# A change to a kernel

A Trainium2 kernel in raw Bass. Each change is traced through the code before it is run; then its result is given, and at the end why.

## The inputs

From the reference program:

~~~python
kernel_name = 'mk_gnn_resnorm_d2_gnn_r8_e5a633'
~~~

The reference program's inputs, by name, type and shape:

~~~text
x: float32 [6250, 256]
src: int32 [100000]
dst: int32 [100000]
L0_gnn_weight: float32 [512, 256]
L0_gnn_bias: float32 [256]
L1_gnn_W_gc: float32 [256, 256]
L1_gnn_b_gc: float32 [256]
L1_gnn_W_res: float32 [256, 256]
L1_gnn_b_res: float32 [256]
L1_gnn_Wg: float32 [256, 64]
L1_gnn_bg: float32 [64]
L1_gnn_w1: float32 [64, 256, 512]
L1_gnn_b1: float32 [64, 512]
L1_gnn_w2: float32 [64, 512, 256]
L1_gnn_b2: float32 [64, 256]
L1_gnn_gamma: float32 [256]
L1_gnn_beta: float32 [256]
~~~

## The kernel

This version passes the check below. Parts that the changes do not touch are left out, as marked.

~~~python
from contextlib import ExitStack
import concourse.bass as bass
from concourse import mybir
F32 = mybir.dt.float32
BF16 = mybir.dt.bfloat16
I32 = mybir.dt.int32
I16 = mybir.dt.int16
U8 = mybir.dt.uint8
F16 = mybir.dt.float16
U32 = mybir.dt.uint32
ALU = mybir.AluOpType
ACT = mybir.ActivationFunctionType
AX = mybir.AxisListType.X
P = 128
QUAD = 4
ROW = QUAD * P
WIN = 128
SUB = 32
GROUP = 8
WINS = GROUP // QUAD
SPAN = 16
PANELS = P // SPAN
SPLIT = 25
TABS = 3
PANEL_TILES = ((8, 9), (4, 21), (2, 74))
GROUP_PANELS = (((1, 1, 6),) * 7 + ((1, 3, 4),) * 2 + ((0, 4, 4),) * 2,
                ((1, 1, 6),) * 9 + ((0, 2, 6), (0, 4, 4)) * 2)
# ... lines 28 to 33 stand in the diff
CAP = 1024
BANK_ROWS = 2
NORM_BANKS = 2
RING = 8
AHEAD = 2
PAIR_SLOTS = 4
OVER = 1 << 20
def ds(start, size):
    return slice(start, start + size) if isinstance(start, int) else bass.ds(start, size)
def wait_count(eng, sem, count):
    if not isinstance(count, int) or count > 0:
        eng.wait_ge(sem, count)
def dense_plan(group_panels):
    first, tile = [], 0
    for m, n in PANEL_TILES:
        first.append(tile)
        tile += m * n
    groups, used = [], [0, 0, 0]
    for counts in group_panels:
        units, slot = [], 0
        for kind, n in enumerate(counts):
            m = PANEL_TILES[kind][0]
            for _ in range(0, n, max(1, QUAD // m)):
                for u in range(max(1, m // QUAD)):
                    t = first[kind] + m * used[kind] + QUAD * u
                    if m >= QUAD:
                        parts = [(slot, 0, QUAD, u == 0, u == m // QUAD - 1)]
                    else:
                        parts = [(slot + k, m * k, m, True, True) for k in range(QUAD // m)]
                    units.append((t, parts))
# ... lines 64 to 79 left out
def gnn_kernel(nc, x, src, dst, w0, bias0, w_gc, b_gc, w_res, b_res, w_gate, b_gate,
# ... lines 81 to 83 left out
    NE, _, H = w1.shape
# ... lines 85 to 91 left out
    assert IT == NT and NT % 2 == 1 and NT % SEVEN == 0 and D == 2 * P and NE <= P
# ... lines 93 to 95 left out
    ST = [(ET - n) // GROUP for n in TD]
# ... lines 97 to 107 left out
    for L in range(2):
        W = WINDOW[L]
        at = [[] for _ in range(ST[L])]
        slices = [(0, 0, 0)] * ST[L]
        for w, units in enumerate(groups[L]):
            for u, unit in enumerate(units):
                at[W * w + u * W // len(units)].append((w,) + unit)
            for k in range(W):
                slices[W * (w + 1) + k] = (w, SLICES * k // W, SLICES * (k + 1) // W)
        units_at.append(at)
        slices_at.append(slices)
        first_unit.append([sum(len(units) for units in at[:st]) for st in range(ST[L])])
        first_panel.append([sum(last for units in at[:st] for unit in units for _, _, _, _, last in unit[2])
# ... lines 121 to 168 left out
    SLOTS = NE * CAP
    MAXBLK = NE + ASSIGN // P
# ... lines 171 to 176 left out
    with ExitStack() as ctx:
# ... lines 178 to 182 left out
        X = sb("X", [P, NT, D], F32)
# ... lines 184 to 200 left out
        wg_s = sb("wg_s", [P, DC, NE], F32)
# ... lines 202 to 206 left out
        bg_s = sb("bg_s", [P, NE], F32)
# ... lines 208 to 217 left out
        banks = [ctx.enter_context(nc.psum_tensor(f"bank{i}", [P, 512], F32)) for i in range(8)]
# ... lines 219 to 255 left out
        at = [0]
        def carve(flat, n, pattern=None, dt=F32, **dims):
            a = flat[:, at[0]:at[0] + n]
            at[0] += n
# ... lines 260 to 270 left out
        assert at[0] <= 2 * GROUP * D
# ... lines 272 to 277 left out
        assert at[0] <= 2 * GROUP * D - PAIR
# ... lines 279 to 282 left out
        at[0] = 4 * D + 2 * D
        G = SEVEN
        logit = carve(gflat, G * NE, "p (t e) -> p t e", t=G)
        top8 = carve(gflat, 8 * G, "p (t e) -> p t e", t=G)
        top8i = carve(gflat, 8 * G, "p (t e) -> p t e", t=G, dt=U32)
        top2f = carve(gflat, 2 * G)
        both = carve(gflat, G * NE // 2, "p (t e) -> p t e", t=G, dt=BF16)
        before = carve(gflat, NE // 2, dt=BF16)
        both_sum = carve(gflat, NE)
        rank = carve(gflat, 2 * G)
        slotf = carve(gflat, 2 * G)
        overf = carve(gflat, 2 * G)
        slot_s = carve(gflat, 4 * G, "p (b t k) -> p b t k", b=2, t=G, dt=I32)
        ids_s = carve(gflat, 4 * G, "p (b t k) -> p b t k", b=2, t=G, dt=I32)
        pick = oh_lo[:, :, :, :, :].rearrange("p a s t n -> p (a s t n)").bitcast(F32)[:, 0:2 * G * NE] \
            .rearrange("p (t k e) -> p t k e", t=G, k=2)
        prod = sums_work[:, 0:2 * G * NE].rearrange("p (t k e) -> p t k e", t=G, k=2)
        ids_t = idx_t[:, 0:2 * NT].rearrange("p (t k) -> p t k", k=2)
        vals_t = code_t[:, 0:2 * NT].rearrange("p (t k) -> p t k", k=2)
        iota_e = carve(gflat, NE)
        upper = carve(gflat, P // 2, dt=BF16)
        upto = carve(gflat, NE)
# ... lines 305 to 308 left out
        ones_b = carve(gflat, P // 2, dt=BF16)
        assert at[0] <= 2 * GROUP * D
        at[0] = 0
# ... lines 312 to 324 left out
        assert at[0] <= DC * ACCW
# ... lines 326 to 330 left out
        at[0] = GROUP * D
# ... lines 332 to 411 left out
        x2T_ready = sem("x2T_ready")
        logit_mm = sem("logit_mm")
        both_ready = sem("both_ready")
        rank_mm = sem("rank_mm")
        slots_ready = sem("slots_ready")
        route_step = sem("route_step")
# ... lines 418 to 451 left out
        def spaced_wait(eng, s, count):
            if isinstance(count, int):
                wait_count(eng, s, count)
            else:
                eng.wait_ge(s, count)
                eng.sem_inc(spacer, 1)
        def parts(tiles):
            if isinstance(tiles[-1], int) and tiles[-1] == NT - 1:
# ... lines 460 to 471 left out
        def bcast(vec, n=P):
            return vec.rearrange("(a n) -> a n", a=1).to_broadcast([n, vec.shape[0]])
        def load_w2(eng, e, b, cond=None):
            eng.dma_start(w2_s[:, b, :, :], w2[ds(e, 1), :, :].rearrange(
                "a (c p) d -> p (a c) d", p=P), cond=cond).then_inc(w2_full[b], 16)
            eng.dma_start(b2_s[:, b, :], b2[ds(e, 1), :].to_broadcast([P, D]), cond=cond
                         ).then_inc(w2_full[b], 16)
        def weights_of(eng, blk):
            e = eng.value_load(blk_e[0:1, ds(blk, 1)], min_val=0, max_val=NE - 1)
# ... lines 481 to 483 left out
        def _(sp):
# ... lines 485 to 505 left out
            sp.dma_start(bg_s[:, :], bcast(b_gate)).then_inc(weights_in, 16)
# ... lines 507 to 563 left out
            for b in range(2):
                e = sp.value_load(blk_e[0:1, b:b + 1], min_val=0, max_val=NE - 1)
# ... lines 566 to 581 left out
            with sp.Fori(0, pairs) as j:
                for b in range(2):
                    blk = 2 * j + b
                    spaced_wait(sp, gid_step, 3 * (blk + 3))
                    load_ids(blk + 4, b)
                    e, fresh = weights_of(sp, blk + 3)
                    spaced_wait(sp, mm1_done, HC * (blk + 2))
                    load_w1(e, 1 - b, fresh)
            for b in range(2):
                spaced_wait(sp, yo_stored[b], 16 * pairs)
                spaced_wait(sp, bid_full[b], 16 * (pairs + 2))
                spaced_wait(sp, w1_full[b], 32 * (pairs + 2 - b))
                spaced_wait(sp, w2_full[b], 32 * (pairs + 1))
                spaced_wait(sp, xg_full[b], 16 * (pairs + 2 - b))
# ... lines 596 to 607 left out
        def _(pool):
# ... lines 609 to 625 left out
            def layer(L, table):
                for t in range(ET - TD[L]):
                    half, k = t // GROUP % 2, t % GROUP
                    if k % 2 == 0:
                        wait_count(pool, pairs_done, (GROUP * STEP0[L] + t) // 2 - GROUP + 1)
                    pool.indirect_dma_start(
                        out=gath[:, half, k, :], out_offset=None, in_=table,
                        in_offset=bass.IndirectOffsetOnAxis(ap=idx_t[:, TD[L] + t:TD[L] + t + 1], axis=0),
                    ).then_inc(gath_full[half * GROUP + k], 16)
            def far_gathers(L, table):
                pool.wait_ge(acc_step, acc_final[L])
                beyond = pool.value_load(flag_s[0:1, 0:1], min_val=0, max_val=ET * P)
                with pool.If(beyond > 0):
                    pool.iota(iota_far, pattern=[[1, FARW]], base=0, channel_multiplier=0,
                              allow_small_or_imprecise_dtypes=True).then_inc(far_const, 1)
                    with pool.Fori(0, ET) as t:
                        spaced_wait(pool, far_taken[L], t + 1)
                        pool.indirect_dma_start(
                            out=far_rows, out_offset=None, in_=table,
                            in_offset=bass.IndirectOffsetOnAxis(ap=far_idx, axis=0)).then_inc(far_gath[L], 16)
            pool.wait_ge(idx_ready, 1)
            layer(0, x[:, :])
            far_gathers(0, x[:, :])
            def stage(_, tiles):
                if len(tiles) == 2:
                    spaced_wait(pool, sums_mm, tiles[1] - 1)
                    pool.tensor_copy(sums_s[:, 1, :, :], acc[:, :, ds(P * tiles[1], P)]).then_inc(sums_staged[1], 1)
            pool.wait_ge(sums_final, 1)
            in_pairs(pool, NT, stage)
            for k in range(4):
                pool.wait_ge(h_stored[k], 16 * (NG7 if k < 3 else 1))
            layer(1, h_d)
            far_gathers(1, h_d)
            pool.wait_ge(sums_final, 2)
            pool.iota(ids_t, pattern=[[P, NT], [N, 2]], base=0, channel_multiplier=1).then_inc(route_const, 1)
            pool.iota(iota_e, pattern=[[1, NE]], base=0, channel_multiplier=0,
                      allow_small_or_imprecise_dtypes=True).then_inc(route_const, 1)
            pool.iota(iota_b, pattern=[[1, BL]], base=0, channel_multiplier=0,
                      allow_small_or_imprecise_dtypes=True).then_inc(route_const, 1)
            pool.memset(before, 0.0).then_inc(route_const, 1)
            pool.memset(both, 0.0).then_inc(route_const, 1)
            pool.memset(upper, 1.0).then_inc(route_const, 1)
            pool.memset(ones_b, 1.0).then_inc(route_const, 1)
            pool.memset(upto, 1.0).then_inc(route_const, 1)
            pool.wait_ge(route_const, 8)
            pool.affine_select(out=upper, in_=upper, compare_op=ALU.is_gt, fill=0.0, base=0,
                               pattern=[[1, P]], channel_multiplier=-1).then_inc(route_const, 1)
            pool.affine_select(out=upto, in_=upto, compare_op=ALU.is_ge, fill=0.0, base=0,
# ... lines 674 to 681 stand in the diff
                                out=slot_d, in_=ids_s[0:rows, b, t, k:k + 1], in_offset=None,
                                out_offset=bass.IndirectOffsetOnAxis(ap=slot_s[0:rows, b, t, k:k + 1], axis=0),
                                bounds_check=SLOTS - 1, oob_is_err=False).then_inc(slots_stored[b], 16)
            in_pairs(pool, NG7, store_slots)
            pool.wait_ge(blocks_ready, 1)
            pool.wait_ge(x2_stored, 16 * NT)
            pairs = pool.value_load(blk_n[0:1, 0:1], min_val=2, max_val=(BL - 8) // 2)
            pool.wait_ge(y_cleared, 16 * NT)
            def gather_rows(blk, b):
                spaced_wait(pool, gid_step, 3 * (blk + 1))
                pool.indirect_dma_start(
                    out=xg_s[:, b, :], out_offset=None, in_=x2_d,
                    in_offset=bass.IndirectOffsetOnAxis(ap=gid_s[:, b:b + 1], axis=0)).then_inc(xg_full[b], 16)
            for b in range(2):
                gather_rows(b, b)
            pool.wait_ge(xg_turned, 1)
            gather_rows(2, 0)
            def blocks(j):
                for b in range(2):
                    blk = 2 * j + b
                    spaced_wait(pool, xg_turned, blk + 2)
                    gather_rows(blk + 3, 1 - b)
                    spaced_wait(pool, yo_ready, blk + 1)
                    pool.indirect_dma_start(
                        out=y_d, in_=yo_s[:, b, :], in_offset=None,
                        out_offset=bass.IndirectOffsetOnAxis(ap=bids_s[:, b:b + 1], axis=0),
                        bounds_check=ASSIGN - 1, oob_is_err=False).then_inc(yo_stored[b], 16)
            with pool.Fori(0, pairs) as j:
                blocks(j)
        @block.scalar
        def _(act):
# ... lines 713 to 759 left out
            def clear_sums(cols):
                n = cols.stop - cols.start if isinstance(cols, slice) else 2 * P
                return act.activation(acc[:, :, cols], small[:, 12:13].unsqueeze(2).to_broadcast([P, DC, n]), ACT.Copy)
            act.wait_ge(fill_set, 2)
            clear_sums(slice(0, ACCW)).then_inc(acc_step, 1)
# ... lines 765 to 768 left out
            for st in range(ST[0]):
                if st < NT:
                    act.dma_start(y_d[2 * P * st:2 * P * (st + 1), :].rearrange("(p r) d -> p r d", p=P),
                                  zero_s[:, :].unsqueeze(1).to_broadcast([P, 2, D])).then_inc(y_cleared, 16)
# ... lines 773 to 788 left out
            def stage_first(i):
                spaced_wait(act, sums_mm, i - 1)
                act.activation(sums_s[:, 0, :, :], acc[:, :, ds(P * i, P)], ACT.Copy
                               ).then_inc(sums_staged[0], 1)
            def square(_, tiles):
                if len(tiles) == 2:
                    stage_first(tiles[0] + 2)
                for b, i in enumerate(tiles):
                    spaced_wait(act, squares, i - 1)
                    spaced_wait(act, sums_used, i + 1)
# ... lines 799 to 802 left out
                else:
                    clear_sums(slice(P * tiles[0], ACCW)).then_inc(acc_step, 1)
            def squares_of(s, groups):
# ... lines 806 to 808 left out
                spaced_wait(act, squares, 2 * G * s + n)
# ... lines 810 to 829 left out
            def stage_sums(tiles):
                for b, i in enumerate(tiles):
                    spaced_wait(act, sums_mm, NT + i - 1)
                    act.activation(sums_s[:, b, :, :], acc[:, :, ds(P * i, P)], ACT.Copy
                                   ).then_inc(sums_staged[b], 1)
            def keep_x2(tiles):
# ... lines 836 to 839 left out
                for b, i in enumerate(tiles):
                    spaced_wait(act, x2_ready, i + 1)
# ... lines 842 to 844 left out
                stage_sums([i for i in ahead if not isinstance(i, int) or i < NT])
# ... lines 846 to 855 left out
            act.activation(vals_t[:, :, 1:2], vals_t[:, :, 1:2], ACT.Exp).then_inc(sqrt_done, 1)
# ... lines 857 to 869 left out
            def hidden(j):
                for b in range(2):
# ... lines 872 to 874 left out
                    spaced_wait(act, yo_ready, blk + 1)
# ... lines 876 to 918 left out
        def _(pe):
# ... lines 920 to 948 left out
            def sums(L, st):
                g = STEP0[L] + st
                half = st % 2
                pe.wait_ge(onehot_ready, g + 1)
                wait_count(pe, part_ready, g)
                for k in range(GROUP):
                    q, t = k // QUAD, k % QUAD
                    pe.wait_ge(gath_full[half * GROUP + k], 16 * (g // 2 + 1))
                    last = pe.matmul(PARTB[SUB * t:SUB * (t + 1), q * D:(q + 1) * D], onehot[:, half, k, :],
                                     gath[:, half, k, :], start=True, stop=True)
# ... lines 959 to 984 left out
            def dense(L, st, a, b):
                w, lo, hi = slices_at[L][st]
                for j in range(max(a, lo), min(b, hi)):
# ... lines 988 to 1000 left out
            def build(L, n, p, e, part):
                _, offset, tiles, first, last_part = part
# ... lines 1003 to 1029 left out
            def step(L, st):
                e = hist_first[st] if L == 0 else HU + first_unit[1][st]
                if L == 0:
                    pe.wait_ge(hist_ready, e + 1)
                    degrees(e, st)
                    e += 1
                n = TILE0[L] + QUAD * first_unit[L][st]
                p = PAN0[L] + first_panel[L][st]
                lo, hi = slices_at[L][st][1:]
                chunks = 1 + sum(len(unit[2]) for unit in units_at[L][st])
                k = 1
                dense(L, st, lo, lo + (hi - lo) // chunks)
                if st > 0:
                    shift(L, st - 1)
                for _, _, unit_parts in units_at[L][st]:
                    pe.wait_ge(hist_ready, e + 1)
                    for part in unit_parts:
                        build(L, n, p, e, part)
                        p += part[4]
                        dense(L, st, lo + (hi - lo) * k // chunks, lo + (hi - lo) * (k + 1) // chunks)
                        k += 1
                    if L == 0:
                        degrees(e, st)
                    n += QUAD
                    e += 1
                for i in preps_at[L][st][0:1]:
                    turn_x(L, i)
                if L == 0:
                    pe.wait_ge(hist_ready, e + 1)
                    degrees(e, st)
                sums(L, st)
                for k, i in enumerate(preps_at[L][st]):
                    if k:
                        turn_x(L, i)
                    prep(L, i)
            for st in range(ST[0]):
                step(0, st)
            shift(0, ST[0] - 1)
            def far_sums(L):
                pe.wait_ge(acc_step, acc_final[L])
                beyond = pe.value_load(flag_s[0:1, 0:1], min_val=0, max_val=ET * P)
                with pe.If(beyond > 0):
                    with pe.Fori(0, ET) as t:
                        spaced_wait(pe, far_gath[L], 16 * (t + 1))
# ... lines 1074 to 1086 left out
                                             start=(c == 0), stop=(c == DC - 1))
                        last.then_inc(sums_mm, 1)
                return body
            far_sums(0)
            pe.wait_ge(sums_final, 1)
            pe.wait_ge(weights0b_in, 16)
            in_pairs(pe, NT, product(0, w0_s, DC))
            pe.wait_ge(acc_step, acc_final[0] + 1)
            pe.wait_ge(sums_used, NT)
            pe.wait_ge(weights1_in, 16)
            pe.wait_ge(h_by_dve, BY_DVE * NG7)
            pe.wait_ge(h_by_act, (SEVEN - BY_DVE) * NG7)
            for st in range(ST[1]):
                step(1, st)
            shift(1, ST[1] - 1)
            far_sums(1)
            pe.wait_ge(sums_final, 2)
            pe.wait_ge(route_const, 10)
            pe.wait_ge(weights1_in, 32)
            agg = product(1, w0_s, DC)
            def logits(pair, tiles, local):
                for b, i in enumerate(tiles):
                    pe.wait_ge(x2_ready, i + 1)
                    for c in range(DC):
                        last = pe.transpose(banks[2 + b][:, c * P:(c + 1) * P], x2_s[:, b, c * P:(c + 1) * P],
                                            ident[:, :])
                    last.then_inc(x2_turned, 1)
                ahead = [i + 2 for i in tiles]
                agg(pair + 1, [i for i in ahead if not isinstance(i, int) or i < NT])
# ... lines 1116 to 1128 stand in the diff
                    pe.matmul(o[:, t + 1:G, :], ones_b, both[:, t:t + 1, :].to_broadcast([P, G - 1 - t, NE]),
                              start=False, stop=False)
                pe.matmul(o, upper, both[:, :, :], start=False, stop=True).then_inc(rank_mm, 1)
            def route(s, groups):
                n = G * len(groups)
                for q in range(0, n, 2):
# ... lines 1135 to 1141 stand in the diff
                    ranks(2 * s, 0)
            agg(0, [0, 1])
            in_pairs(pe, NG7, route)
            pe.wait_ge(blk_step, 1)
            pe.matmul(banks[4][0:NE, 0:1], before, ones_b[:, 0:1], start=True, stop=True).then_inc(blk_mm, 1)
            pe.wait_ge(blk_step, 2)
            pe.matmul(banks[5][0:NE, 0:1], upto[0:NE, :], cnt[0:NE, 2:3], start=True, stop=True
                      ).then_inc(blk_mm, 1)
            pe.wait_ge(blk_step, 3)
            pe.matmul(banks[4][0:1, 0:BL], ones_f[0:NE, 0:1], reached[0:NE, :], start=True, stop=True)
            pe.matmul(banks[5][0:1, 0:BL], cnt[0:NE, 2:3], reached[0:NE, :], start=True, stop=True)
            pe.matmul(banks[2][0:1, 0:1], ones_f[0:NE, 0:1], cnt[0:NE, 2:3], start=True, stop=True
                      ).then_inc(blk_mm, 1)
            pe.wait_ge(blocks_ready, 1)
            pairs = pe.value_load(blk_n[0:1, 0:1], min_val=2, max_val=(BL - 8) // 2)
            def turn(blk, n_before, b):
                pe.wait_ge(xg_full[b], 16 * (n_before + 1))
                wait_count(pe, xgT_ready, blk - 1)
                wait_count(pe, b1T_ready, blk - 1)
                for c in range(DC):
                    last = pe.transpose(banks[b][:, c * P:(c + 1) * P], xg_s[:, b, c * P:(c + 1) * P], ident[:, :])
                last.then_inc(xg_turned, 1)
            def product1(blk, n_before, b):
                pe.wait_ge(w1_full[b], 32 * (n_before + 1))
                spaced_wait(pe, xgT_ready, blk + 1)
                pe.transpose(banks[b][:, D:D + HC], b1r_s[0:HC, b, :], ident[0:HC, 0:HC]).then_inc(b1_turned, 1)
                for c in range(HC):
                    wait_count(pe, gelu_done, HC * (blk - 1) + c + 1 if not isinstance(blk, int) or blk > 0 else 0)
                    for d in range(DC):
# ... lines 1171 to 1194 left out
            spaced_wait(pe, gelu_done, HC * (2 * pairs + 1))
# ... lines 1196 to 1230 left out
        def _(dve):
# ... lines 1232 to 1241 left out
            dve.sem_inc(tabs_made, 1)
            dve.wait_ge(dst_in, 3 * 16)
            link(v.tensor_copy(dstF, dstI))
            dve.sem_inc(tabs_made, 1)
            link(v.tensor_reduce(wmin, dstF.rearrange("p (c e) -> p c e", c=QUAD * CH), AX, ALU.min))
            link(v.tensor_scalar(wmin, wmin, float(N - 1), None, ALU.min))
            dve.sem_inc(tabs_made, 1)
            dve.wait_ge(tabs_done, CH)
            link(v.tensor_scalar(idx_t[:, :], srcT, float(N - 1), None, ALU.min))
            dve.sem_inc(idx_ready, 1)
# ... lines 1252 to 1257 left out
            v.tensor_reduce(two_min, tile_min[:, A_T + B_T:TC].rearrange("p (q h) -> p q h", h=2), AX, ALU.min)
            link(v.tensor_reduce(row_min, tile_min.rearrange("p (q h) -> p q h", h=QUAD), AX, ALU.min))
            link(v.tensor_reduce(pair_min, row_min[:, 0:A_T // QUAD].rearrange("p (q h) -> p q h", h=2), AX, ALU.min))
# ... lines 1261 to 1264 left out
            for mins, m in ((pair_min, 8), (b_min, 4), (c_min, 2)):
                n = mins.shape[1]
                last = v.tensor_copy(base_row[:, at_tile:at_tile + m * n].rearrange("p (q h) -> p q h", h=m),
                                     mins.unsqueeze(2).to_broadcast([1, n, m]))
# ... lines 1269 to 1271 left out
            last = v.tensor_tensor(off_row.rearrange("p (q h) -> p q h", h=QUAD),
                                   off_row.rearrange("p (q h) -> p q h", h=QUAD),
                                   q_min.unsqueeze(2).to_broadcast([1, NWIN - QROW0, QUAD]), ALU.subtract)
            link(last)
            dve.sem_inc(base_made, 1)
# ... lines 1277 to 1285 left out
            for j in range(QUAD):
                at = slice(SUB * j, SUB * (j + 1))
                v.tensor_scalar(shift_at[at, :], banks[0][at, 0:ET - TE].rearrange("p (q h) -> p h q", h=QUAD)[:, j, :],
                                part_col[at, 0:1], float(-SUB * j), ALU.add, ALU.add)
# ... lines 1290 to 1294 left out
            v.tensor_scalar(maskT[:, 0:TC], relT[:, 0:TC], float(SPAN), None, ALU.is_ge)
# ... lines 1296 to 1299 left out
            link(v.tensor_scalar(tmpT[:, TE:ET], tmpT[:, TE:ET], float(WIN), None, ALU.is_ge))
            v.tensor_tensor(maskT[:, TE:TC], maskT[:, TE:TC], tmpT[:, TE:TC], ALU.max)
            link(v.scalar_tensor_tensor(maskT[:, TC:ET], relT[:, TC:ET], float(SUB), tmpT[:, TC:ET],
                                        ALU.is_ge, ALU.max))
            v.scalar_tensor_tensor(rel_t[:, 0:twice], maskT[:, TE:TC], float(PAD), rel_t[:, 0:twice], ALU.mult, ALU.add)
            link(v.tensor_copy(tmpT[:, 0:TC], hiT[:, 0:TC].bitcast(I32)))
            link(v.scalar_tensor_tensor(code_t[:, :], tmpT[:, 0:TC], float(SPAN), relT[:, 0:TC], ALU.mult, ALU.add))
            link(v.scalar_tensor_tensor(code_t[:, :], maskT[:, 0:TC], float(PAD), code_t[:, :], ALU.mult, ALU.add))
            v.scalar_tensor_tensor(relT, dstT, 1.0, maskT, ALU.add, ALU.mult)
            link(v.scalar_tensor_tensor(tmpT, dstT, float(N), maskT, ALU.is_lt, ALU.mult))
            v.tensor_scalar(far_t[:, :], relT, -1.0, None, ALU.add)
            link(v.tensor_reduce(small[:, 9:10], tmpT, AX, ALU.add))
            dve.sem_inc(tabs_made, 1)
# ... lines 1313 to 1322 left out
            dve.sem_inc(win_set, 1)
            dve.wait_ge(weights_in, 3 * 16)
            dve.wait_ge(const_set, 5)
            def one_hots(L, st):
# ... lines 1327 to 1330 left out
                v.tensor_tensor(onehot[:, st % 2, :, :],
                                ascending.unsqueeze(1).to_broadcast([P, GROUP, SUB]),
                                rel_t[:, TD[L] - TE + GROUP * st:TD[L] - TE + GROUP * (st + 1)].unsqueeze(2)
                                .to_broadcast([P, GROUP, SUB]), ALU.is_equal).then_inc(onehot_ready, 1)
            def shifts(L, st):
                g = STEP0[L] + st
                wait_count(dve, shift_done, g - 1)
                for q in range(WINS):
                    last = v.tensor_scalar(shift_s[:, st % 2, q, :], iota_code[:, 0:WIN],
                                           shift_at[:, QOFF[L] + WINS * st + q:QOFF[L] + WINS * st + q + 1], None, ALU.is_equal)
                last.then_inc(shift_ready, 1)
            def degree_one_hots(e, t):
                wait_count(dve, hist_done, e - TABS + 1)
                b = e % TABS
                for o, io, w, part in ((oh_lo[:, b, 0, :, :], row_lo, P, 0), (oh_hi[:, b, :, :], row_hi, NT, 1),
                                       (oh_lo[:, b, 1, :, :], row_lo, P, 2)):
                    last = v.tensor_tensor(
                        o, io.unsqueeze(1).to_broadcast([P, QUAD, w]),
                        lohi_t[:, part, t:t + QUAD].unsqueeze(2).to_broadcast([P, QUAD, w]), ALU.is_equal)
                last.then_inc(hist_ready, 1)
            def src_one_hots(u, t):
# ... lines 1352 to 1356 left out
                v.tensor_tensor(oh_lo[:, e % TABS, 0, :, :], iota_code[:, 0:P].unsqueeze(1).to_broadcast([P, QUAD, P]),
                                lohi_t[:, 0, t:t + QUAD].unsqueeze(2).to_broadcast([P, QUAD, P]), ALU.is_equal
                                ).then_inc(hist_ready, 1)
            def code_one_hots(L, u, t):
                for k in range(QUAD):
                    n = TILE0[L] + QUAD * u + k
                    wait_count(dve, code_done, n + 1 - RC)
                    v.tensor_scalar(codes[n % RC], iota_code[:, :], code_t[:, t + k:t + k + 1], None, ALU.is_equal
# ... lines 1365 to 1383 left out
            def first_tile(L, w, slot):
                return [t + part[1] for t, unit_parts in groups[L][w] for part in unit_parts
                        if part[0] == slot and part[3]][0]
# ... lines 1387 to 1425 left out
            def add_bias0(unit):
# ... lines 1427 to 1430 left out
                for i, n in turn_units[unit:unit + 4]:
                    dve.wait_ge(prep_mm, i + n)
                    xi = X[:, i:i + n, :]
                    last = v.tensor_tensor(xi, xi, row_bias.unsqueeze(1).to_broadcast([P, n, D]), ALU.add)
# ... lines 1435 to 1441 left out
            def far_windows(L):
                dve.wait_ge(acc_step, acc_final[L])
                beyond = dve.value_load(flag_s[0:1, 0:1], min_val=0, max_val=ET * P)
                with dve.If(beyond > 0):
                    dve.wait_ge(far_const, L + 1)
                    with dve.Fori(0, ET) as t:
                        v.tensor_copy(far_idx, idx_t[:, bass.ds(t, 1)])
                        v.tensor_copy(far_dst, far_t[:, bass.ds(t, 1)]).then_inc(far_step[L], 1)
                        spaced_wait(dve, far_step[L], (NFAR + 1) * t + 1)
                        dve.sem_inc(far_taken[L], 1)
                        with dve.Fori(0, NFAR) as w:
                            v.tensor_scalar(far_onehot, iota_far, far_dst, None, ALU.is_equal
                                            ).then_inc(far_ready[L], 1)
                            dve.wait_ge(far_mm[L], NFAR * t + w + 1)
                            v.tensor_scalar(far_dst, far_dst, float(-FARW), None, ALU.add)
# ... lines 1457 to 1460 left out
                            spaced_wait(dve, far_step[L], (NFAR + 1) * t + w + 2)
                dve.sem_inc(sums_final, 1)
# ... lines 1463 to 1466 left out
            link(v.tensor_scalar(rdeg[:, DEG_IN, :], rdeg[:, RS_IN, :], 0.5, 1.0, ALU.mult, ALU.max))
            v.reciprocal(rdeg[:, R_IN, :], rdeg[:, DEG_IN, :])
            link(v.reciprocal(rdeg[:, TMP, :], rdeg[:, DEG_OUT, :]))
            dve.sem_inc(deg_ready, 1)
            dve.wait_ge(x_biased, 1)
            dve.wait_ge(y_back, 16 * (SEVEN - 1))
            def combine(_, tiles):
                for b, i in enumerate(tiles):
                    dve.wait_ge(sums_mm, i + 1)
                    yi = Y[:, ds(i, 1), :].rearrange("p a d -> p (a d)")
                    v.scalar_tensor_tensor(yi, banks[b][:, 0:D], rdeg[:, R_IN, ds(i, 1)], yi, ALU.mult, ALU.add
                                           ).then_inc(sums_used, 1)
            def residual(tiles):
                for b, i in enumerate(tiles):
                    xi = X[:, ds(i, 1), :].rearrange("p a d -> p (a d)")
                    v.scalar_tensor_tensor(xi, Y[:, ds(i, 1), :].rearrange("p a d -> p (a d)"),
                                           row_t[:, RN, ds(i, 1)], xi, ALU.mult, ALU.add).then_inc(raw_ready, 1)
                for b, i in enumerate(tiles):
                    spaced_wait(dve, raw_ready, i + 1)
                    v.bn_stats(stats[:, ds(i, 1), :].rearrange("p a s -> p (a s)"),
                               X[:, ds(i, 1), :].rearrange("p a d -> p (a d)")).then_inc(stats_done, 1)
            def norms(s, n):
                spaced_wait(dve, norms_done, s + 1)
                rn = row_t[:, RN, ds(2 * G * s, n)]
                v.reciprocal(rn, rn).then_inc(norms_ready, 1)
                spaced_wait(dve, norms_ready, s + 1)
            def combine_and_finish(s, groups):
# ... lines 1494 to 1496 left out
                for q in range(0, n, 2):
                    combine(q, [2 * G * s + t for t in (q, q + 1) if t < n])
                    if not (isinstance(s, int) and s == 0):
# ... lines 1500 to 1509 left out
            def row_norm(roots):
# ... lines 1511 to 1514 left out
                link(v.tensor_tensor(row_t[:, DIFF, :], row_t[:, DIFF, :], row_t[:, DIFF, :], ALU.mult))
                link(v.scalar_tensor_tensor(row_t[:, VAR, :], row_t[:, DIFF, :], D / 4.0, row_t[:, VAR, :],
                                            ALU.mult, ALU.add))
                link(v.tensor_scalar(row_t[:, VAR, :], row_t[:, VAR, :], 1.0 / D, LN_EPS, ALU.mult, ALU.add))
                dve.sem_inc(rsqrt_asked, 1)
                dve.wait_ge(sqrt_done, roots)
                link(v.reciprocal(row_t[:, RSTD, :], row_t[:, RSTD, :]))
                link(v.scalar_tensor_tensor(row_t[:, NMR, :], row_t[:, SUM, :], -0.5, row_t[:, RSTD, :],
                                            ALU.mult, ALU.mult))
            row_norm(2)
            v.tensor_tensor(row_t[:, RSTD, :], row_t[:, RSTD, :], rdeg[:, RS_OUT, :], ALU.mult)
            v.tensor_tensor(row_t[:, NMR, :], row_t[:, NMR, :], rdeg[:, RS_OUT, :], ALU.mult)
            link(v.reciprocal(rdeg[:, SQ_OUT, :], rdeg[:, RS_OUT, :]))
            dve.sem_inc(scales_made, 1)
            def norm_x(_, tiles):
                for i in tiles[:BY_DVE]:
                    xi = X[:, ds(i, 1), :].rearrange("p a d -> p (a d)")
                    v.tensor_scalar(xi, xi, row_t[:, RSTD, ds(i, 1)], row_t[:, NMR, ds(i, 1)], ALU.mult, ALU.add
# ... lines 1533 to 1536 left out
            def add_bias(i):
                dve.wait_ge(prep_mm, NT + i + 1)
                dve.wait_ge(ys_stored, 16 * (NT + i))
                v.scalar_tensor_tensor(ys[:, :], MB[:, 0:D], rdeg[:, SQ_OUT, i:i + 1], bias_s[:, :], ALU.mult, ALU.add
# ... lines 1541 to 1547 left out
                    shifts(1, st)
                    for i in preps_at[1][st - 1] if st > 0 else []:
                        add_bias(i)
                    add_panels(1, st)
                for k, (_, t, _) in enumerate(units_at[1][st]):
                    src_one_hots(u + k, t)
                    code_one_hots(1, u + k, t)
                    if k == 0:
                        spread_step()
                if not units_at[1][st]:
                    spread_step()
            dve.wait_ge(sums_mm, NT)
            added[0] += 1
            for st in range(ST[1]):
                step1(st)
            add_windows(1, ST[1] - 2)
            add_bias(NT - 1)
            add_windows(1, ST[1] - 1)
            far_windows(1)
            dve.wait_ge(route_const, 10)
            dve.wait_ge(y_back, 32 * (SEVEN - 1))
            STEPS = 13
            def make_x2(tiles):
                for b, i in enumerate(tiles):
                    dve.wait_ge(sums_mm, NT + i + 1)
                    wait_count(dve, x2_turned, i - 1)
                    wait_count(dve, x2_kept, i - 1)
                    v.scalar_tensor_tensor(x2_s[:, b, :], banks[b][:, 0:D], rdeg[:, RS_IN, ds(i, 1)],
                                           Y[:, ds(i, 1), :].rearrange("p a d -> p (a d)"), ALU.mult, ALU.add
# ... lines 1577 to 1583 stand in the diff
                    logit, banks[4 + half][:, 0:G * NE].rearrange("p (t e) -> p t e", t=G),
                    bg_s[:, :].unsqueeze(1).to_broadcast([P, G, NE]), ALU.add), spaced=True)
                for t in range(G):
                    last = v.max(top8[:, t, :], logit[:, t, :])
                step(g, 2, last, spaced=True)
                for t in range(G):
                    last = v.max_index(top8i[:, t, :], top8[:, t, :], logit[:, t, :])
                step(g, 3, last)
            def mark(g):
                step(g, 4, v.tensor_copy(top2f.rearrange("p (t k) -> p t k", k=2), top8i[:, :, 0:2]))
                step(g, 5, v.tensor_tensor(pick.rearrange("p t k e -> p (t k) e"),
                                           iota_e.unsqueeze(1).to_broadcast([P, 2 * G, NE]),
                                           top2f.unsqueeze(2).to_broadcast([P, 2 * G, NE]), ALU.is_equal))
                v.tensor_copy(vals_t[:, ds(G * g, G), :], top8[:, :, 0:2])
                if isinstance(g, int) and g == NG7 - 1:
                    v.tensor_tensor(both[:, 0:G - 1, :], pick[:, 0:G - 1, 0, :], pick[:, 0:G - 1, 1, :], ALU.add)
                    step(g, 6, v.memset(both[:, G - 1, :], 0.0))
                    step(g, 7, v.tensor_tensor(both[0:LAST, G - 1, :], pick[0:LAST, G - 1, 0, :],
                                               pick[0:LAST, G - 1, 1, :], ALU.add))
                else:
                    dve.sem_inc(route_step, 1)
# ... lines 1605 to 1611 stand in the diff
                step(g, 8, last)
                step(g, 9, v.tensor_reduce(rank, prod.rearrange("p t k e -> p (t k) e"), AX, ALU.add))
                v.tensor_reduce(both_sum, both.rearrange("p t e -> p e t"), AX, ALU.add)
                v.scalar_tensor_tensor(slotf, top2f, float(CAP), rank, ALU.mult, ALU.add)
                step(g, 10, v.tensor_scalar(overf, rank, float(CAP), float(OVER), ALU.is_ge, ALU.mult))
                step(g, 11, v.tensor_tensor(before, before, both_sum, ALU.add))
                spaced_wait(dve, slots_stored[half], 32 * G * s)
                v.tensor_copy(ids_s[:, half, :, :], ids_t[:, ds(G * g, G), :]).then_inc(route_step, 1)
# ... lines 1620 to 1625 stand in the diff
                    dve.wait_ge(y_last, 32)
                for q in range(0, n, 2):
                    make_x2([2 * G * s + t for t in (q, q + 1) if t < n])
                    if not (isinstance(s, int) and s == 0):
                        if q == 0:
                            choose(2 * s - 1, 1)
                        if q == 2:
# ... lines 1633 to 1638 stand in the diff
                        mark(2 * s)
                    if q == G + 5:
                        place(s, 2 * s, 0)
                if len(groups) == 1:
                    choose(2 * s, 0)
                    mark(2 * s)
                    place(s, 2 * s, 0)
            in_pairs(dve, NG7, route)
            dve.sem_inc(blk_step, 1)
            link(v.tensor_tensor(vals_t[:, :, 1:2], vals_t[:, :, 1:2], vals_t[:, :, 0:1], ALU.subtract))
            dve.sem_inc(rsqrt_asked, 1)
            dve.wait_ge(blk_mm, 1)
            link(v.tensor_scalar(cnt[0:NE, 0:1], banks[4][0:NE, 0:1], float(CAP), float(P - 1), ALU.min, ALU.add))
            link(v.tensor_copy(cnt[0:NE, 1:2].bitcast(I32), cnt[0:NE, 0:1]))
            link(v.tensor_scalar(cnt[0:NE, 1:2].bitcast(I32), cnt[0:NE, 1:2].bitcast(I32), 7, None,
                                 ALU.arith_shift_right))
            link(v.tensor_copy(cnt[0:NE, 2:3], cnt[0:NE, 1:2].bitcast(I32)))
            dve.sem_inc(blk_step, 1)
            dve.wait_ge(blk_mm, 2)
            link(v.tensor_copy(cnt[0:NE, 3:4], banks[5][0:NE, 0:1]))
            link(v.tensor_scalar(reached[0:NE, :], iota_b[0:NE, :], cnt[0:NE, 3:4], None, ALU.is_ge))
            dve.sem_inc(blk_step, 1)
            dve.wait_ge(blk_mm, 3)
            ex, pre = banks[4][0:1, 0:BL], banks[5][0:1, 0:BL]
            dve.wait_ge(x2_kept, NT)
            v.tensor_scalar(blk_e[:, :], ex, float(NE - 1), None, ALU.min)
            link(v.tensor_scalar(blk_row[0:1, 0, :], ex, float(CAP), None, ALU.mult))
            link(v.tensor_tensor(blk_row[0:1, 1, :], iota_b[0:1, :], pre, ALU.subtract))
            link(v.scalar_tensor_tensor(blk_row[0:1, 2, :], blk_row[0:1, 1, :], float(P), blk_row[0:1, 0, :],
                                        ALU.mult, ALU.add))
            link(v.tensor_scalar(blk_s[:, :], blk_row[0:1, 2, :], float(SLOTS), None, ALU.min))
# ... lines 1670 to 1674 left out
            link(v.tensor_tensor(blk_new[:, 2:BL], blk_row[0:1, 1, 2:BL], blk_row[0:1, 0, 2:BL], ALU.mult))
# ... lines 1676 to 1678 left out
            dve.sem_inc(blocks_ready, 1)
            dve.wait_ge(sqrt_done, 3)
            link(v.tensor_scalar(vals_t[:, :, 0:1], vals_t[:, :, 1:2], 1.0, None, ALU.add))
            link(v.reciprocal(vals_t[:, :, 0:1], vals_t[:, :, 0:1]))
            link(v.tensor_tensor(vals_t[:, :, 1:2], vals_t[:, :, 1:2], vals_t[:, :, 0:1], ALU.mult))
            pairs = dve.value_load(blk_n[0:1, 0:1], min_val=2, max_val=(BL - 8) // 2)
            def row_ids(blk, n_before, b):
                dve.wait_ge(bid_full[b], 16 * (n_before + 1))
                spaced_wait(dve, xg_turned, blk - 1)
                v.tensor_scalar(tmp_s[:, 0:1], bids_all[:, ds(blk, 1)], float(N), float(-N), ALU.is_ge, ALU.mult
                                ).then_inc(gid_step, 1)
                spaced_wait(dve, gid_step, 3 * blk + 1)
                v.tensor_tensor(tmp_s[:, 1:2], bids_all[:, ds(blk, 1)], tmp_s[:, 0:1], ALU.add).then_inc(gid_step, 1)
                dve.wait_ge(gid_step, 3 * blk + 2)
                v.tensor_scalar(gid_s[:, b:b + 1], tmp_s[:, 1:2], float(N - 1), None, ALU.min).then_inc(gid_step, 1)
            def copy_xT(blk, b):
                dve.wait_ge(xg_turned, blk + 1)
                wait_count(dve, mm1_done, HC * (blk - 1) if not isinstance(blk, int) or blk > 1 else 0)
                v.tensor_copy(xgT[:, b, :, :], banks[b][:, 0:D].rearrange("p (c n) -> p c n", c=DC)
                              ).then_inc(xgT_ready, 1)
            def copy_b1(blk, b):
                dve.wait_ge(b1_turned, blk + 1)
                wait_count(dve, gelu_done, HC * (blk - 1) if not isinstance(blk, int) or blk > 1 else 0)
                v.tensor_copy(b1T[:, b, :], banks[b][:, D:D + HC]).then_inc(b1T_ready, 1)
            def blocks(j):
                for b in range(2):
# ... lines 1705 to 1708 left out
                    spaced_wait(dve, yo_stored[b], 16 * j)
# ... lines 1710 to 1722 left out
            def add_experts(u):
                i, n = pair_units[u]
                dve.wait_ge(y_full[u % PAIR_SLOTS], 32 * (u // PAIR_SLOTS + 1))
                for k, before_it, done in ((0, None, ya_added), (1, ya_added, yb_added)):
                    for t in range(n):
# ... lines 1728 to 1730 left out
                        v.scalar_tensor_tensor(yi, y01_s[u % PAIR_SLOTS][:, k, t, :], vals_t[:, i + t, k:k + 1],
                                               yi, ALU.mult, ALU.add).then_inc(done, 1)
# ... lines 1733 to 1750 left out
            dve.sem_inc(col_step, 1)
# ... lines 1752 to 1754 left out
            link(v.tensor_tensor(scale_c, root_c, gamma_c, ALU.mult))
            link(v.tensor_tensor(shift_c, col_stat[:, :, 0], scale_c, ALU.mult))
            link(v.tensor_tensor(shift_c, beta_c, shift_c, ALU.subtract))
            dve.sem_inc(col_step, 1)
            def row_stats(g):
# ... lines 1760 to 1768 left out
                dve.sem_inc(rows_known, 1)
            def row_scales(g):
# ... lines 1771 to 1774 left out
                link(v.scalar_tensor_tensor(row_t[:, NMR, i:i + n], row_stat[:, i:i + n, 0], -1.0, rstd,
                                            ALU.mult, ALU.mult))
                dve.sem_inc(norm_known, 1)
# ... lines 1778 to 1804 left out
~~~

## The check

Each version is built for the chip and then run in the instruction-level simulator with its race detector on. The run must end, and the outputs must be finite and agree with the reference within bounds. A version can fail by a data race, a semaphore race, a deadlock, NaN or inf, wrong values, a read of memory that it has not written, or a refusal by the build. The simulator fills memory that was never written with NaN and refuses most reads of bytes that still belong to an earlier tile.

## Change 1, to the kernel above

~~~diff
--- before.py
+++ after.py
@@ -28,6 +28,7 @@
 WINDOW = (5, 4)
 ADDS = 2
 SEVEN = 7
+FIRST = 4
 PAD = 8191
 LN_EPS = 1e-5
 BN_EPS = 1e-5
@@ -674,8 +675,13 @@
                                pattern=[[1, NE]], channel_multiplier=-1).then_inc(route_const, 1)
             def store_slots(_, groups):
                 for b, g in enumerate(groups):
-                    spaced_wait(pool, slots_ready, g + 1)
+                    if isinstance(g, int) and g == 0:
+                        pool.wait_ge(slots_ready, 1)
+                    else:
+                        spaced_wait(pool, slots_ready, g + 2)
                     for t in range(G):
+                        if isinstance(g, int) and g == 0 and t == FIRST:
+                            pool.wait_ge(slots_ready, 2)
                         rows = LAST if isinstance(g, int) and G * g + t == NT - 1 else P
                         for k in range(2):
                             pool.indirect_dma_start(
@@ -1116,13 +1122,25 @@
                 for b, i in enumerate(tiles):
                     pe.wait_ge(x2T_ready, i + 1)
                     half, t = local[b] // G, local[b] % G
+                    if isinstance(i, int) and FIRST <= i < G:
+                        half = 3
                     for c in range(DC):
                         last = pe.matmul(banks[4 + half][:, t * NE:(t + 1) * NE], x2T[:, b, c, :], wg_s[:, c, :],
                                          start=(c == 0), stop=(c == DC - 1))
                     last.then_inc(logit_mm, 1)
+            def ranks_first(lo, hi, part):
+                pe.wait_ge(both_ready, part + 1)
+                wait_count(pe, slots_ready, part)
+                o = banks[6][:, 0:G * NE].rearrange("p (t e) -> p t e", t=G)
+                pe.matmul(o[:, lo:hi, :], ones_b, before.unsqueeze(1).to_broadcast([P, hi - lo, NE]),
+                          start=True, stop=False)
+                for t in range(lo, hi - 1):
+                    pe.matmul(o[:, t + 1:hi, :], ones_b, both[:, t:t + 1, :].to_broadcast([P, hi - 1 - t, NE]),
+                              start=False, stop=False)
+                pe.matmul(o[:, lo:hi, :], upper, both[:, lo:hi, :], start=False, stop=True).then_inc(rank_mm, 1)
             def ranks(g, half):
-                pe.wait_ge(both_ready, g + 1)
-                wait_count(pe, slots_ready, g - 1)
+                pe.wait_ge(both_ready, g + 2)
+                wait_count(pe, slots_ready, g)
                 o = banks[6 + half][:, 0:G * NE].rearrange("p (t e) -> p t e", t=G)
                 pe.matmul(o, ones_b, before.unsqueeze(1).to_broadcast([P, G, NE]), start=True, stop=False)
                 for t in range(G - 1):
@@ -1135,7 +1153,12 @@
                     local = [t for t in (q, q + 1) if t < n]
                     if q == 4 and not (isinstance(s, int) and s == 0):
                         ranks(2 * s - 1, 1)
-                    if q == G + 5:
+                    if isinstance(s, int) and s == 0:
+                        if q == FIRST + 2:
+                            ranks_first(0, FIRST, 0)
+                        if q == G + 3:
+                            ranks_first(FIRST, G, 1)
+                    elif q == G + 5:
                         ranks(2 * s, 0)
                     logits(G * s + q // 2, [2 * G * s + t for t in local], local)
                 if len(groups) == 1:
@@ -1577,7 +1600,7 @@
                                            ).then_inc(x2_ready, 1)
             def step(g, n, ins, spaced=False):
                 ins.then_inc(route_step, 1)
-                (spaced_wait if spaced else wait_count)(dve, route_step, STEPS * g + n)
+                (spaced_wait if spaced else wait_count)(dve, route_step, STEPS * (g + 1) + n)
             def choose(g, half):
                 dve.wait_ge(logit_mm, G * (g + 1))
                 step(g, 1, v.tensor_tensor(
@@ -1605,7 +1628,7 @@
                     step(g, 7, v.tensor_tensor(both, pick[:, :, 0, :], pick[:, :, 1, :], ALU.add))
                 dve.sem_inc(both_ready, 1)
             def place(s, g, half):
-                dve.wait_ge(rank_mm, g + 1)
+                dve.wait_ge(rank_mm, g + 2)
                 o = banks[6 + half][:, 0:G * NE].rearrange("p (t e) -> p t e", t=G)
                 for k in range(2):
                     last = v.tensor_tensor(prod[:, :, k, :], pick[:, :, k, :], o, ALU.mult)
@@ -1620,6 +1643,43 @@
                 step(g, 13, v.tensor_tensor(slot_s[:, half, :, :].rearrange("p t k -> p (t k)"), slotf, overf,
                                             ALU.add))
                 dve.sem_inc(slots_ready, 1)
+            def place_first(lo, hi, part):
+                at, m = slice(lo, hi), 2 * (hi - lo)
+                flat = slice(2 * lo, 2 * hi)
+                c = part - 1
+                dve.wait_ge(logit_mm, hi)
+                step(c, 1, v.tensor_tensor(
+                    logit[:, at, :], banks[4 + 3 * part][:, NE * lo:NE * hi].rearrange("p (t e) -> p t e", e=NE),
+                    bg_s[:, :].unsqueeze(1).to_broadcast([P, hi - lo, NE]), ALU.add))
+                for t in range(lo, hi):
+                    last = v.max(top8[:, t, :], logit[:, t, :])
+                step(c, 2, last)
+                for t in range(lo, hi):
+                    last = v.max_index(top8i[:, t, :], top8[:, t, :], logit[:, t, :])
+                step(c, 3, last)
+                step(c, 4, v.tensor_copy(top2f[:, flat].rearrange("p (t k) -> p t k", k=2), top8i[:, at, 0:2]))
+                step(c, 5, v.tensor_tensor(pick[:, at, :, :].rearrange("p t k e -> p (t k) e"),
+                                           iota_e.unsqueeze(1).to_broadcast([P, m, NE]),
+                                           top2f[:, flat].unsqueeze(2).to_broadcast([P, m, NE]), ALU.is_equal))
+                v.tensor_copy(vals_t[:, at, :], top8[:, at, 0:2]).then_inc(route_step, 1)
+                step(c, 7, v.tensor_tensor(both[:, at, :], pick[:, at, 0, :], pick[:, at, 1, :], ALU.add))
+                dve.sem_inc(both_ready, 1)
+                v.tensor_copy(ids_s[:, 0, at, :], ids_t[:, at, :])
+                dve.wait_ge(rank_mm, part + 1)
+                o = banks[6][:, 0:G * NE].rearrange("p (t e) -> p t e", t=G)
+                for k in range(2):
+                    last = v.tensor_tensor(prod[:, at, k, :], pick[:, at, k, :], o[:, at, :], ALU.mult)
+                step(c, 8, last)
+                step(c, 9, v.tensor_reduce(rank[:, flat], prod[:, at, :, :].rearrange("p t k e -> p (t k) e"), AX,
+                                           ALU.add))
+                v.scalar_tensor_tensor(slotf[:, flat], top2f[:, flat], float(CAP), rank[:, flat], ALU.mult, ALU.add)
+                step(c, 10, v.tensor_scalar(overf[:, flat], rank[:, flat], float(CAP), float(OVER), ALU.is_ge,
+                                            ALU.mult))
+                step(c, 11, v.tensor_tensor(slot_s[:, 0, at, :].rearrange("p t k -> p (t k)"), slotf[:, flat],
+                                            overf[:, flat], ALU.add))
+                dve.sem_inc(slots_ready, 1)
+                step(c, 12, v.tensor_reduce(both_sum, both[:, at, :].rearrange("p t e -> p e t"), AX, ALU.add))
+                step(c, 13, v.tensor_tensor(before, before, both_sum, ALU.add))
             def route(s, groups):
                 n = G * len(groups)
                 if len(groups) == 1:
@@ -1633,6 +1693,12 @@
                             mark(2 * s - 1)
                         if q == 4:
                             place(s - 1, 2 * s - 1, 1)
+                    if isinstance(s, int) and s == 0:
+                        if q == FIRST:
+                            place_first(0, FIRST, 0)
+                        if q == G + 1:
+                            place_first(FIRST, G, 1)
+                        continue
                     if q == G + 1:
                         choose(2 * s, 0)
                     if q == G + 3:
~~~

### Trace

1. Hunks in order.
- Constant `FIRST = 4`, with `G = SEVEN = 7`.
- Pool `store_slots`: group 0 waits `slots_ready` 1, then 2 at t=4; other groups wait `g + 2`.
- PE `logits`: tiles 4..6 go to `banks[7]` instead of `banks[4]`.
- PE `ranks_first`: new, uses bank 6, `both_ready`, `slots_ready`, `rank_mm`. `ranks` thresholds rise by one.
- PE `route`: at s=0 the rank products move to q=6 and q=10.
- DVE `step`: base becomes `STEPS * (g + 1)`. `place` waits `g + 2`.
- DVE `place_first`: new, touches logit, top8, top8i, top2f, pick, vals_t, both, ids_s, prod, rank, slotf, overf, slot_s, both_sum, before.
- DVE `route`: at s=0 calls it at q=4 and q=8, then `continue`.

2. `route_step` count. Does each part make 13 increments? Steps 1 to 5 give 5, `v.tensor_copy(vals_t[:, at, :], ...).then_inc(route_step, 1)` gives 6, steps 7 to 13 give 13. Part 0 has c=-1, so its first wait is 13*0+1 = 1 and its last is 13. Part 1 has c=0: waits 14 to 26. Group 1 then starts with `STEPS * (1 + 1) + 1` = 27. For a general g the previous group ends at 13(g+1). The counts agree.

3. Same-engine reads in `place_first`. The Trainium skill's Vector engine page says the DRAIN does not make a same-engine read-after-write safe, so each link needs its wait. logit→max: step 1. top8→max_index: step 2. top8i→top2f: step 3. top2f→pick: step 4. pick→both: step 5. prod→rank: step 8. rank→slotf and overf: step 9. slotf has no increment, yet step 10 is a later instruction on the strict FIFO Vector queue, and its completion is waited before step 11 reads slotf. both_sum→before: step 12. Reading `both` at step 12 comes after step 7's wait. All are closed.

4. Does Pool see `ids_s`? `v.tensor_copy(ids_s[:, 0, at, :], ids_t[:, at, :])` carries no increment any more. Steps 8 to 11 follow it on the same in-order engine and each is waited before `dve.sem_inc(slots_ready, 1)`. The kernel's far path hands `far_idx` to Pool the same way, through the next copy's increment. Part 1 writes `ids_s` and `slot_s` tiles 4..6 while Pool's DMAs may still read tiles 0..3: disjoint elements. Pool reads t=4 only after `slots_ready` 2. Reuse of half 0 by group 2 still waits `slots_stored[half], 32 * G * s` = 224 = 14 DMAs of 16. Closed.

5. Logit banks. Tile 3 is the last one in bank 4 columns 0..4NE; `dve.wait_ge(logit_mm, 4)` then lets DVE read bank 4 while PE runs tiles 4 and 5. Would that collide? Tiles 4..6 have half=3, so `banks[4 + 3]` = bank 7, at columns t*NE. Part 1 reads `banks[4 + 3 * part]` = bank 7, columns 4NE to 7NE, after `logit_mm` 7. PE tiles 7..13 have half=1, bank 5. Tile 14 returns to bank 4 only after its `x2_ready` 15, issued by DVE after both parts. No overlap of bank between engines.

6. Bank 7 has another user, `ranks` with half=1, first at s=1, q=4 for g=1. It waits `both_ready` 3, which DVE raises after part 1's read. Was bank 7 free before tile 4? PE passed `sums_final` 2, which DVE raises after the windows of layer 1; tile 4 also waits for `x2T_ready` 5. The layer uses of bank 7 itself are left out.

7. Bank 6. Part 0 writes tiles 0..3, the `start=True` matmul covering all of `o[:, 0:4]`; then t=0,1,2 accumulate on t+1..3, then `upper`. DVE waits `rank_mm` 1 before reading. Part 1 clears the bank's bits by `start=True`, but waits `slots_ready` 1, after DVE's step 8 read of part 0. It writes `o[:, 4:7]`, with t=4,5 accumulating. DVE waits `rank_mm` 2. `ranks(2, 0)` waits `slots_ready` 2, so part 1's read is over; `ranks(3, 1)` waits 3, group 1's placement. Ordered.

8. Is `before` stale in part 1? Steps 12 and 13 come after `slots_ready` 1, so that wait alone would not cover them. However PE also waits `both_ready` 2, raised after step 13 of part 0 was waited (13) and part 1's step 7. `before` then holds the per-partition sums of tiles 0..3, and `ones_b` turns them into counts. PE's read in part 0 finished at `rank_mm` 1, ahead of the write. Group 1 waits `both_ready` 3, which follows step 26. The ranks equal those of the undivided group.

9. Deadlock? DVE at q=4 has issued `make_x2` for tiles 4, 5, then waits `logit_mm` 4, supplied by PE q=0 and q=2. After `both_ready` 1 it waits `rank_mm` 1, which PE gives at q=6, after `logits` for tiles 4, 5. Those need `x2_ready` 6, already raised, ACT's copies (partly left out), and agg of tiles 6, 7, whose sums DVE has not to consume yet. At q=8 DVE has issued tiles 8, 9; `logit_mm` 7 needs tile 6, from PE q=6. `rank_mm` 2 comes at PE q=10, after logits of tiles 8, 9. Tile 9's `x2_ready` 10 is raised. No cycle in the printed lines.

10. The `continue` for s=0 skips `choose`, `mark` and `place` of group 0 only; s=1 then runs `choose(1, 1)` at q=0, waiting `logit_mm` 14. Middle s: PE `elif q == G + 5` still calls `ranks(2 * s, 0)`. Last s with one group: n=7, so the trailing `ranks` and `place` run with thresholds g+2. The total of `slots_ready` is NG7+1 and Pool's last wait is (NG7-1)+2. Equal.

11. Earlier first use of aliased scratch: `prod` lies in `sums_work`, `pick` in `oh_lo`. Those are written at q=4 rather than later. Layer users of `oh_lo` ended before `sums_final` 2; other users of `sums_work` are left out, but every later group uses it alongside the same pipeline. Operands keep their shapes and dtypes, sliced in t; bank 7 reads are one PSUM input with an SBUF bias, which VectorE allows.

12. Weighing: no disagreement of counts, banks or values was found. The riskiest new access is PE's read of `before` in part 1, closed by `pe.wait_ge(both_ready, part + 1)`. What remains open is only in left-out lines (bank 7's earlier users, `sums_work`). The forecast is a pass.

Verdict before the run: it passes the check (chance of passing: 87 in 100).

### Result

The version passed the check. It also gave the right result on a Trainium2 chip.

## Why change 1 passed

A near version failed with a data race:

~~~text
PsumBankConflict: PSUM bank conflict (core 0): PE WRITE(bank4) and the earlier DVE READ(bank4) both use PSUM bank 4, partitions 0-31, and nothing orders them: the earlier instruction is DVE instruction #2386 and engine PE is only synchronized with DVE instructions through #2385.
Prior Instruction I-31193 : DVE TensorTensor wait:S[logit_mm]>=4 out=[dt.float32@gath_set+1536:[[4096, 128], [1, 256]]] in=[dt.float32@bank4_set:[[512, 128], [1, 256]], dt.float32@bg_s_set:[[64, 128], [0, 4], [1, 64]]] op=AluOpType.add  update:S[route_step]++1
[cut]
~~~

From that version to this one:

~~~diff
--- before.py
+++ after.py
@@ -1123,4 +1123,6 @@
                     pe.wait_ge(x2T_ready, i + 1)
                     half, t = local[b] // G, local[b] % G
+                    if isinstance(i, int) and FIRST <= i < G:
+                        half = 3
                     for c in range(DC):
                         last = pe.matmul(banks[4 + half][:, t * NE:(t + 1) * NE], x2T[:, b, c, :], wg_s[:, c, :],
@@ -1648,5 +1650,5 @@
                 dve.wait_ge(logit_mm, hi)
                 step(c, 1, v.tensor_tensor(
-                    logit[:, at, :], banks[4][:, NE * lo:NE * hi].rearrange("p (t e) -> p t e", e=NE),
+                    logit[:, at, :], banks[4 + 3 * part][:, NE * lo:NE * hi].rearrange("p (t e) -> p t e", e=NE),
                     bg_s[:, :].unsqueeze(1).to_broadcast([P, hi - lo, NE]), ALU.add))
                 for t in range(lo, hi):
~~~

The early part was most likely to break on the logit bank. In the DVE `route` at s=0, `place_first(0, FIRST, 0)` runs after `make_x2` for tiles 4 and 5. It waits only `dve.wait_ge(logit_mm, hi)` with hi = 4, then reads tiles 0 to 3 out of bank 4. Meanwhile PE may already be on tile 4: its inputs come from `make_x2`, issued before that read, so no wait of PE covers the read.

The passing version sends tiles 4 to 6 elsewhere: `if isinstance(i, int) and FIRST <= i < G: half = 3` puts them in bank 7. Part 1 reads them through `banks[4 + 3 * part]`. When DVE reads bank 7 at `logit_mm` 7, PE has moved to tile 7, which has half 1 and uses bank 5. Bank 4 is next written by tile 14, after `x2_ready` 15, which DVE issues after both parts.

The near version lacks both edits: it sends tiles 4 to 6 to bank 4, and both parts read `banks[4]`. Its message names the DVE add with `S[logit_mm]>=4` reading 256 columns of `bank4_set`, four tiles of 64. Against it stands a PE write to bank 4, likely tile 4's matmul, with PE synchronized only through #2385 while the read is #2386.

The deciding rule is a skill page's, and the message enforces it: PSUM must be guarded by bank and quadrant, so disjoint columns do not help.

The trace in hindsight. The forecast was right. Step 5 decided it: it asked whether the read at `logit_mm` 4 meets tiles 4 and 5 in bank 4, and closed it with half = 3 and `banks[4 + 3 * part]`; the near version fails there. The recounts hold: 13 increments per part, group 1's first wait at 27, `slots_stored` at 224, and a last Pool wait of NG7 + 1. Steps 6, 9 and 11 rested partly on left-out lines: bank 7's earlier users, ACT's copies, and other users of `sums_work`. The check settles those for the simulator; the separate chip run gave the right result.

To carry over. When a group's PSUM results are read in parts while the matmuls for the rest still run, check that the later matmuls write another bank (or quadrant) than the one being read, since disjoint columns of one bank still collide. Then check who next writes the borrowed bank.
